# A change to a kernel

A Trainium2 kernel in raw Bass. Each change is traced through the code before it is run; then its result is given, and at the end why.

## The inputs

The reference program's inputs, by name, type and shape:

~~~text
x: float32 [8192, 128]
adj: float32 [8192, 8192]
L0_gnn_edge_index: int32 [2, 100]
L0_gnn_L: float32 [2, 2]
L0_gnn_mass: float32 [8192]
L0_gnn_evals0: float32 [64]
L0_gnn_evals1: float32 [128]
L0_gnn_diffusion_time: float32 [2, 128]
L1_gnn_Wq: float32 [128, 128]
L1_gnn_bq: float32 [128]
L1_gnn_Wk: float32 [128, 128]
L1_gnn_bk: float32 [128]
L1_gnn_Wv: float32 [128, 128]
L1_gnn_bv: float32 [128]
L1_gnn_Ws: float32 [128, 128]
L1_gnn_bs: float32 [128]
L1_gnn_Wb: float32 [384, 1]
~~~

## The kernel

This version passes the check below. Parts that the changes do not touch are left out, as marked.

~~~python
from contextlib import ExitStack
import numpy as np
import concourse.bass as bass
from concourse import mybir
F32 = mybir.dt.float32
BF16 = mybir.dt.bfloat16
U32 = mybir.dt.uint32
I32 = mybir.dt.int32
ALU = mybir.AluOpType
ACT = mybir.ActivationFunctionType
AX_X = mybir.AxisListType.X
P = 128
N = 8192
C = 128
T = N // P
V0, V1 = 64, 128
H, HC = 4, 32
BANK = 512
HALF = N // 2
NBUF = 4
EPS = 1e-5
SCALE = float(1.0 / np.sqrt(np.float32(HC)))
FAR = 1e30
CREDIT = 1
SEG = 1024
SEGS = HALF // SEG
NCAND = N // SEG * 8
SLOTS = [k - 1 for k, tiles in ((29, 1), (16, 1), (15, 1), (14, 2), (13, 4), (12, 4), (11, 7), (10, 8), (9, 9), (8, 9),
                            (7, 8), (6, 5), (5, 3), (4, 2)) for _ in range(tiles)]
assert len(SLOTS) == T and SLOTS == sorted(SLOTS, reverse=True)
FEWEST, NCLS = 4, 16
MOST = FEWEST + NCLS - 1
ROW = 260
AT_COL, AT_VAL, AT_ID = C, C + NCAND, C + 2 * NCAND
WIDE0 = [sum(SLOTS[:j]) + j for j in range(T + 1)]
RING = 3
WAYS_SLOTS = {ways: [sum(SLOTS[j % ways:j + 1:ways]) for j in range(T)] for ways in (2, RING)}
def runs(key):
    out = []
    for j in range(T):
        if j and key(j) == key(j - 1):
            out[-1][1] += 1
        else:
            out.append([j, 1])
    return out
def for_tiles(eng, body, ways, step=None, per=None):
    if ways == 2:
        parts = runs(lambda j: (SLOTS[j], SLOTS[min(j + 2, T - 1)], j >= T - 2, j < 4))
    else:
        parts = runs(lambda j: (SLOTS[j], j < 4))
    for first, tiles in parts:
        turns = tiles // ways if tiles >= 2 * ways else 0
        if turns:
            assert first >= 2 * ways
            with eng.Fori(0, turns) as turn:
                if step:
                    step.enter(turn, sum(per(first + k) for k in range(ways)))
                for k in range(ways):
                    body(first + k, turn)
                if step:
                    step.leave(turns)
        for j in range(first + ways * turns, first + tiles):
            body(j, 0)
class Steps:
    def __init__(self, eng, sem, carrier=None):
        self.eng, self.sem, self.base, self.turn, self.k, self.carrier = eng, sem, 0, None, 0, carrier
    def __call__(self, ins, carry=False):
        self.k += 1
        ins.then_inc(self.sem, 1)
        past = self.base if self.turn is None else self.turn * self.per + self.base
        self.eng.wait_ge(self.sem, past + self.k)
        if carry and self.turn is not None:
            self.eng.sem_inc(self.carrier, 1)
    def enter(self, turn, per):
        self.base += self.k
        self.turn, self.per, self.k = turn, per, 0
    def leave(self, turns):
        assert self.k == self.per, (self.k, self.per)
        self.base += turns * self.per
        self.turn, self.k = None, 0
def build_program(nc, x, adj, mass, evals0, evals1, diff_time, Wq, bq, bq_row, Wk, bk, bk_row, Wv, bv, Ws, bs, Wb, out):
    with ExitStack() as ctx:
        def sb(name, shape, dt=F32):
            return ctx.enter_context(nc.sbuf_tensor(name, shape, dt))
        def sem(name):
            return ctx.enter_context(nc.semaphore(name))
        keep = nc.dram_tensor("kept_rows", [N, 2 * C], F32, kind="Internal").ap()
        records = nc.dram_tensor("records", [N, ROW], F32, kind="Internal").ap()
        y_table = nc.dram_tensor("y_table", [N, C], F32, kind="Internal").ap()
        kv_table = nc.dram_tensor("kv_table", [N, 2 * C], F32, kind="Internal").ap()
        xsq_rows = nc.dram_tensor("xsq_rows", [N, 5 * C], F32, kind="Internal").ap()
        REC = T * ROW
# ... lines 93 to 98 left out
        adj0 = N + REC
# ... lines 100 to 102 left out
        free_at = [0]
        def carve(words):
            free_at[0] += words
            return arena[:, free_at[0] - words:free_at[0]]
        KMAX = SLOTS[0]
# ... lines 108 to 110 left out
        free_at[0] = adj0
        y_prod = [carve(SLOTS[b] * C) for b in range(2)]
        assert free_at[0] <= adj0 + N
        free_at[0] = 0
        drawn_kv = [carve((SLOTS[b] + 1) * 2 * C) for b in range(RING)]
        qk_prod = carve((KMAX + 1) * C)
        ev_prod = [carve((SLOTS[b] + 1) * C) for b in range(RING)]
        pre_all = carve(N).rearrange("p (t c) -> p t c", c=C)
        assert free_at[0] >= adj0 + N
        cols_all = carve(WIDE0[T]).bitcast(U32)
        valid_all = carve(WIDE0[T])
        lower_all = carve(WIDE0[T])
        xsqkv = [carve(5 * C) for b in range(2)]
        xsq_in = [carve(3 * C) for b in range(RING)]
        catf = [carve(3 * C) for b in range(RING)]
        out_rows = [carve(C) for b in range(RING)]
        att = carve(C)
        logits = carve((KMAX + 1) * H)
        assert free_at[0] <= 3 * N + REC
        ident = sb("ident", [P, P])
# ... lines 131 to 138 left out
        b_all = sb("b_all", [P, 4 * C])
        bq_col = sb("bq_col", [P, 1])
        bk_col = sb("bk_col", [P, 1])
        Wb_rows = sb("Wb_rows", [P, 3 * C])
        xm = [sb(f"xm{b}", [P, C]) for b in range(NBUF)]
        minus_half = sb("minus_half", [P, 1])
# ... lines 145 to 151 left out
        rstd = sb("rstd", [P, 1])
# ... lines 153 to 157 left out
        cat = sb("cat", [P, 3 * C])
# ... lines 159 to 187 left out
        top = sb("top", [P, 32])
        draw_cols = [sb(f"draw_cols{b}", [P, KMAX], U32) for b in range(2)]
        weight = [sb(f"weight{b}", [P, KMAX]) for b in range(2)]
        stats = sb("stats", [P, 6])
        mom = sb("mom", [P, 2])
        root = sb("root", [P, 1])
        mean_all = sb("mean_all", [P, T])
        var_all = sb("var_all", [P, T])
        eps_col = sb("eps_col", [P, 1])
        draw2_cols = [sb(f"draw2_cols{b}", [P, KMAX], U32) for b in range(RING)]
        draw_id = [sb(f"draw_id{b}", [P, 1], U32) for b in range(RING)]
        diag = sb("diag", [P, T])
        small = sb("small", [P, 24])
        rstd_all = sb("rstd_all", [P, T])
        NHOT = NCLS * T
        hot = junk[1][:, 0:NHOT]
        up = arena[:, adj0:adj0 + NHOT]
        place = arena[:, adj0 + NHOT:adj0 + 2 * NHOT]
        no_rows = sb("no_rows", [P, BANK], BF16)
        bank = [ctx.enter_context(nc.psum_tensor(f"bank{b}", [P, BANK], F32)) for b in range(8)]
# ... lines 208 to 242 left out
        inv_ready = sem("inv_ready")
# ... lines 244 to 249 left out
        N_CONST = 16
        N_READY = 2 * SEGS + 4 + 2 * NCLS
        carried = sem("carried")
# ... lines 253 to 270 left out
        fast_step = sem("fast_step")
# ... lines 272 to 279 left out
        rowT_psum = sem("rowT_psum")
        rowT_ready = sem("rowT_ready")
        lin_ready = sem("lin_ready")
        lin_used = sem("lin_used")
# ... lines 284 to 287 left out
        xsq_back = [sem(f"xsq_back{b}") for b in range(RING)]
        cols_back = [sem(f"cols_back{b}") for b in range(RING)]
        drawn2 = [sem(f"drawn2{b}") for b in range(RING)]
        drawn2_used = sem("drawn2_used")
        xr_copied = sem("xr_copied")
        arg_ready = sem("arg_ready")
        e_ready = sem("e_ready")
        z_ready = sem("z_ready")
        ez_ready = sem("ez_ready")
        blended = sem("blended")
        power_ready = sem("power_ready")
        final_ready = sem("final_ready")
        final_stored = [sem(f"final_stored{b}") for b in range(RING)]
        def dense_sync(sp):
            sp.wait_ge(adj_summed, 2 * T)
            with sp.Fori(0, T) as t:
                for half in range(2):
                    sp.wait_ge(turned_psum[1], (t * 8 + 4 * half - 4 if half else t * 8) + CREDIT)
                    sp.dma_start(adj_buf[half], adj[bass.ds(t * P, P), half * HALF:(half + 1) * HALF])\
                      .then_inc(block_landed[half], 16)
                sp.wait_ge(x1_ready, t + CREDIT)
                sp.dma_start(x_tile[:], x[bass.ds(t * P, P), :]).then_inc(x_landed, 16)
                sp.wait_ge(kept_ready, t + 1 + CREDIT)
                sp.dma_start(keep[bass.ds(t * P, P), :], kept[:]).then_inc(kept_stored, 16)
            sp.wait_ge(kept_stored, 16 * T + CREDIT)
            with sp.Fori(0, T) as t:
# ... lines 314 to 323 left out
        def dense_pool(pool):
            with pool.Fori(0, T) as t:
                pool.wait_ge(var_ready, t + 1)
                pool.tensor_tensor(rstd[:], moments[:, 1:2], minus_half[:], ALU.pow).then_inc(rstd_ready, 1)
            with pool.Fori(0, T) as t:
                pool.wait_ge(var2_ready, t + 1)
                pool.tensor_tensor(rstd[:], moments[:, 1:2], minus_half[:], ALU.pow).then_inc(rstd2_ready, 1)
# ... lines 331 to 351 left out
                def add_group(j):
                    pe.wait_ge(turned_sbuf[j % 2], t * 8 + (j // 2 + 1) + CREDIT)
                    for i in range(4):
                        m = 4 * j + i
                        mm = pe.matmul(bank[2][:, 0:C], turned[j % 2][:, i * P:(i + 1) * P], y_rows[:, m, :],
                                       start=m == 0, stop=m == T - 1)
                    mm.then_inc(turned_used[j % 2], 1)
                    return mm
# ... lines 360 to 389 left out
                    def add_values(j):
                        pe.wait_ge(p_sbuf[j % 2], u * 8 + (j // 2 + 1) + CREDIT)
                        for i in range(4):
                            m = 4 * j + i
                            mm = pe.matmul(bank[2][:, 0:HC], turned[j % 2][:, i * P:(i + 1) * P],
                                           v_rows[:, m, h * HC:(h + 1) * HC], start=m == 0, stop=m == T - 1)
                        mm.then_inc(p_used[j % 2], 1)
                        return mm
# ... lines 398 to 411 left out
            def normalise(src, dst, asked, given, count):
                step(dve.reduce_sum(moments[:, 0:1], src, AX_X))
                step(dve.tensor_scalar(moments[:, 0:1], moments[:, 0:1], 1.0 / C, None, ALU.mult))
                step(dve.tensor_scalar(centred[:], src, moments[:, 0:1], None, ALU.subtract))
                step(dve.scalar_tensor_tensor(out=squares[:], in0=centred[:], scalar=1.0, in1=centred[:],
                                              op0=ALU.mult, op1=ALU.mult, accum_out=moments[:, 1:2]))
                dve.tensor_scalar(moments[:, 1:2], moments[:, 1:2], 1.0 / C, EPS, ALU.mult, ALU.add).then_inc(asked, 1)
                dve.wait_ge(given, count)
                return dve.tensor_scalar(dst, centred[:], rstd[:], None, ALU.mult)
# ... lines 421 to 493 left out
        def at(first, turn, ways=2):
            return first + ways * turn
        def stored(first, turn, ways=2):
            return 16 * (first // ways) + 16 * turn
        def gathered(first, turn, ways):
            return 16 * SLOTS[first] * turn + 16 * WAYS_SLOTS[ways][first]
        def own_and_slots(first, turn, ways):
            return bass.ds(WIDE0[first] + ways * (SLOTS[first] + 1) * turn, SLOTS[first] + 1)
        def slots_of(first, turn, ways):
            return bass.ds(WIDE0[first] + 1 + ways * (SLOTS[first] + 1) * turn, SLOTS[first])
        def carry(eng, carrier, turn):
            if not isinstance(turn, int):
                eng.sem_inc(carrier, 1)
        def sparse_sync(sp):
# ... lines 508 to 512 left out
            def load_cols(first, turn):
                b, t = first % RING, at(first, turn, RING)
                if first >= RING:
                    sp.wait_ge(drawn2_used, t - (RING - 1))
                carry(sp, carried_sp, turn)
                sp.dma_start(draw2_cols[b][:, 0:SLOTS[first]], cols_all[:, slots_of(first, turn, RING)])\
                  .then_inc(cols_back[b], 16)
            def load_rows(first, turn):
                b, t = first % RING, at(first, turn, RING)
                rows = bass.ds(t * P, P)
                sp.dma_start(drawn_kv[b][:, 0:2 * C], xsq_rows[rows, 3 * C:]).then_inc(xsq_back[b], 16)
                if first >= RING:
                    sp.wait_ge(blended, t - (RING - 1))
                carry(sp, carried_sp, turn)
                sp.dma_start(xsq_in[b], xsq_rows[rows, 0:3 * C]).then_inc(xsq_back[b], 16)
            def load(first, turn):
                if first >= RING:
                    load_cols(first, turn)
                load_rows(first, turn)
# ... lines 532 to 539 left out
        def gather(pool, table, cols, s, to, done):
            pool.indirect_dma_start(out=to, out_offset=None, in_=table,
                                    in_offset=bass.IndirectOffsetOnAxis(ap=cols[:, s:s + 1], axis=0)).then_inc(done, 16)
        def scatter(pool, table, ids, of, done):
            pool.indirect_dma_start(out=table, out_offset=bass.IndirectOffsetOnAxis(ap=ids, axis=0), in_=of,
                                    in_offset=None).then_inc(done, 16)
        def sparse_pool(pool):
# ... lines 547 to 551 left out
            def store_kv(first, turn):
                p = first % 2
                pool.wait_ge(lin_used, at(first, turn) + 1)
                carry(pool, carried_pool, turn)
                scatter(pool, kv_table, draw_id[p][:], xsqkv[p][:, 3 * C:], kv_stored[p])
            def draw(first, turn):
                p = first % 2
                pool.wait_ge(draw_ready, at(first, turn) + 1)
                if first >= 2:
                    pool.wait_ge(drawn_used, at(first, turn) - 1)
                carry(pool, carried_pool, turn)
                for s in range(SLOTS[first]):
                    gather(pool, y_table, draw_cols[p], s, drawn_y[p][:, s * C:(s + 1) * C], drawn[p])
                if first >= 2:
                    store_kv(first - 2, turn)
# ... lines 567 to 569 left out
            for p in range(2):
                pool.wait_ge(kv_stored[p], 16 * (T // 2))
            def power(first, turn):
                t = at(first, turn, RING)
                pool.wait_ge(blended, t + 1)
                pool.tensor_tensor(rstd_all[:, bass.ds(t, 1)], var_all[:, bass.ds(t, 1)], minus_half[:], ALU.pow)\
                    .then_inc(power_ready, 1)
            def store_out(first, turn):
                b = first % RING
                pool.wait_ge(final_ready, at(first, turn, RING) + 1)
                carry(pool, carried_pool, turn)
                scatter(pool, out, draw_id[b][:], out_rows[b], final_stored[b])
            def draw2(first, turn):
                b = first % RING
                pool.wait_ge(cols_back[b], stored(first, turn, RING) + 16)
                carry(pool, carried_pool, turn)
                for s in range(SLOTS[first]):
                    gather(pool, kv_table, draw2_cols[b], s, drawn_kv[b][:, (s + 1) * 2 * C:(s + 2) * 2 * C], drawn2[b])
                if first >= 3:
                    power(first - 3, turn)
                if first >= 4:
                    store_out(first - 4, turn)
# ... lines 592 to 596 left out
        def sparse_scalar(act):
            def store_xsq(first, turn):
                p, t = first % 2, at(first, turn)
                act.wait_ge(lin_used, t + 1)
                act.dma_start(xsq_rows[bass.ds(t * P, P), :], xsqkv[p]).then_inc(xsq_stored[p], 16)
            def layer0(first, turn):
                t = at(first, turn)
                act.wait_ge(mean_ready, t + 1)
                act.activation(root[:], mom[:, 1:2], ACT.Sqrt, bias=eps_col[:]).then_inc(root_ready, 1)
                if first >= 1:
                    store_xsq(first - 1, turn)
                act.wait_ge(rowT_psum, t + 1)
                act.activation(x1T[:], bank[4][:, 0:P], ACT.Copy).then_inc(rowT_ready, 1)
            for_tiles(act, layer0, 2)
            store_xsq(T - 1, 0)
            def exp_z(first, turn):
                act.wait_ge(z_ready, at(first, turn, RING) + 1)
                act.activation(small[:, 20:21], small[:, 16:17], ACT.Exp, scale=-1.0).then_inc(ez_ready, 1)
            def layer1(first, turn):
                b, t = first % RING, at(first, turn, RING)
                act.wait_ge(xsq_back[b], 2 * stored(first, turn, RING) + 32)
                act.activation(catf[b][:, C:2 * C], xsq_in[b][:, C:2 * C], ACT.Copy).then_inc(xr_copied, 1)
                act.wait_ge(arg_ready, t + 1)
                e = logits[:, 0:(SLOTS[first] + 1) * H]
                act.activation(e, e, ACT.Exp).then_inc(e_ready, 1)
                if first >= 1:
                    exp_z(first - 1, turn)
            for_tiles(act, layer1, RING)
            exp_z(T - 1, 0)
        def sparse_tensor(pe):
            def layer0(first, turn):
                p, t = first % 2, at(first, turn)
                pe.wait_ge(drawn_used, t + 1)
                for s in range(SLOTS[first]):
                    pe.matmul(bank[p][:, 0:C], ident[:], y_prod[p][:, s * C:(s + 1) * C], start=s == 0, stop=False)
                pe.matmul(bank[p][:, 0:C], ident[:], rec[:, t, 0:C], start=False, stop=True).then_inc(pre_ready, 1)
                pe.wait_ge(row_ready, t + 1)
                pe.transpose(bank[4][:, 0:P], xsqkv[p][:, 0:C], ident[:]).then_inc(rowT_psum, 1)
                pe.wait_ge(rowT_ready, t + 1)
                pe.matmul(bank[6 + p][:], x1T[:], W_all[:], start=True, stop=True).then_inc(lin_ready, 1)
            for_tiles(pe, layer0, 2)
            def layer1(first, turn):
                b = first % RING
                pe.wait_ge(drawn2_used, at(first, turn, RING) + 1)
                for s in range(SLOTS[first] + 1):
                    mm = pe.matmul(bank[b][:, 0:C], ident[:], ev_prod[b][:, s * C:(s + 1) * C], start=s == 0,
                                   stop=s == SLOTS[first])
                mm.then_inc(att_ready, 1)
            for_tiles(pe, layer1, RING)
        def sparse_vector(dve):
            step = Steps(dve, fast_step, carried)
            def wide(ap, n):
                return ap.unsqueeze(2).to_broadcast([P, ap.shape[1], n])
            def over(ap, n):
                return ap.unsqueeze(1).to_broadcast([P, n, ap.shape[1]])
            def fill(first, turn):
                p, t, K = first % 2, at(first, turn), SLOTS[first]
                rounds = -(-K // 8)
                dve.wait_ge(record_back, t * 16 + 16)
                step(dve.scalar_tensor_tensor(out=codes[0][:], in0=rec[:, t, AT_VAL:AT_VAL + NCAND], scalar=0.0,
                                              in1=rec[:, t, AT_COL:AT_COL + NCAND], op0=ALU.is_gt, op1=ALU.mult))
                step(dve.scalar_tensor_tensor(out=codes[0][:], in0=rec[:, t, AT_COL:AT_COL + NCAND],
                                              scalar=rec[:, t, AT_ID + 1:AT_ID + 2], in1=codes[0][:],
                                              op0=ALU.not_equal, op1=ALU.mult), True)
                held = codes[0]
                for r in range(rounds):
                    eight = top[:, 8 * r:8 * r + 8]
                    step(dve.max(eight, held[:]), r + 1 < rounds)
                    if r + 1 < rounds:
                        rest = codes[1 + r % 2]
                        step(dve.match_replace(rest[:], eight, held[:], 0.0), True)
                        held = rest
                same = match[:, 0:K * NCAND].rearrange("p (s c) -> p s c", c=NCAND)
                step(dve.tensor_tensor(same, wide(top[:, 0:K], NCAND), over(codes[0][:], K), ALU.is_equal))
                step(dve.tensor_tensor(same, same, over(rec[:, t, AT_VAL:AT_VAL + NCAND], K), ALU.mult))
                dve.tensor_reduce(weight[p][:, 0:K], same, AX_X, ALU.add)
                at_slots = slots_of(first, turn, 2)
                dve.tensor_scalar(valid_all[:, at_slots], top[:, 0:K], 0.0, None, ALU.is_gt)
                dve.tensor_scalar(lower_all[:, at_slots], top[:, 0:K], 0.0, -FAR, ALU.is_equal, ALU.mult)
                dve.tensor_copy(id_all[:, bass.ds(t, 1)], rec[:, t, AT_ID:AT_ID + 1])
                step(dve.tensor_scalar(draw_cols[p][:, 0:K], top[:, 0:K], 1.0, 0.0, ALU.subtract, ALU.max))
                dve.tensor_copy(cols_all[:, at_slots], draw_cols[p][:, 0:K]).then_inc(draw_ready, 1)
            def weigh_y(first, turn):
                p, t, K = first % 2, at(first, turn), SLOTS[first]
                dve.wait_ge(drawn[p], gathered(first, turn, 2))
                dve.tensor_tensor(y_prod[p][:, 0:K * C].rearrange("p (s c) -> p s c", c=C),
                                  drawn_y[p][:, 0:K * C].rearrange("p (s c) -> p s c", c=C),
                                  wide(weight[p][:, 0:K], C), ALU.mult).then_inc(drawn_used, 1)
            def measure(first, turn):
                dve.wait_ge(pre_ready, at(first, turn) + 1)
                carry(dve, carried, turn)
                step(dve.bn_stats(stats[:], bank[first % 2][:, 0:C]), True)
                dve.bn_aggr(mom[:], stats[:]).then_inc(mean_ready, 1)
            def take_lin(first, turn):
                p, t = first % 2, at(first, turn)
                dve.wait_ge(lin_ready, t + 1)
                if first >= 2:
                    dve.wait_ge(kv_stored[p], stored(first, turn))
                dve.tensor_copy(draw_id[p][:], id_all[:, bass.ds(t, 1)])
                dve.tensor_tensor(xsqkv[p][:, C:], bank[6 + p][:], b_all[:], ALU.add).then_inc(lin_used, 1)
            def normalise_x1(first, turn):
                p, t = first % 2, at(first, turn)
                dve.wait_ge(root_ready, t + 1)
                if first >= 2:
                    dve.wait_ge(xsq_stored[p], stored(first, turn))
                step(dve.reciprocal(rstd[:], root[:]))
                dve.tensor_scalar(xsqkv[p][:, 0:C], bank[p][:, 0:C], mom[:, 0:1], rstd[:], ALU.subtract, ALU.mult)\
                   .then_inc(row_ready, 1)
            def layer0(first, turn):
                weigh_y(first, turn)
                if first + 2 < T:
                    fill(first + 2, turn)
                measure(first, turn)
                if first >= 1:
                    take_lin(first - 1, turn)
                normalise_x1(first, turn)
            for t in range(T):
                dve.scalar_tensor_tensor(out=rec[:, t, 0:C], in0=y_rows[:, t, :], scalar=diag[:, t:t + 1],
                                         in1=rec[:, t, 0:C], op0=ALU.mult, op1=ALU.add).then_inc(own_added, 1)
            dve.wait_ge(y_stored, 16 * 4)
            dve.wait_ge(own_added, T)
            dve.memset(valid_all, 1.0)
            step(dve.memset(lower_all, 0.0))
            fill(0, 0)
            fill(1, 0)
            for_tiles(dve, layer0, 2, step, lambda first: 6 + 2 * -(-SLOTS[first + 2] // 8))
            take_lin(T - 1, 0)
            def score(first, turn):
                b, K = first % RING, SLOTS[first] + 1
                at_slots = own_and_slots(first, turn, RING)
                dve.wait_ge(drawn2[b], gathered(first, turn, RING))
                dve.wait_ge(xsq_back[b], 2 * stored(first, turn, RING) + 32)
                kv = drawn_kv[b][:, 0:K * 2 * C].rearrange("p (s c) -> p s c", c=2 * C)
                qk = qk_prod[:, 0:K * C]
                step(dve.tensor_tensor(qk.rearrange("p (s c) -> p s c", c=C), kv[:, :, 0:C],
                                       over(xsq_in[b][:, 2 * C:], K), ALU.mult))
                lg = logits[:, 0:K * H]
                lg3 = lg.rearrange("p (s h) -> p s h", h=H)
                lgT = lg.rearrange("p (s h) -> p h s", h=H)
                step(dve.tensor_reduce(lg, qk.rearrange("p (x c) -> p x c", c=HC), AX_X, ALU.add))
                step(dve.scalar_tensor_tensor(out=lg3, in0=lg3, scalar=SCALE, in1=wide(lower_all[:, at_slots], H),
                                              op0=ALU.mult, op1=ALU.add))
                step(dve.tensor_reduce(small[:, 0:H], lgT, AX_X, ALU.max))
                dve.tensor_tensor(lg3, lg3, over(small[:, 0:H], K), ALU.subtract).then_inc(arg_ready, 1)
            def weigh_v(first, turn):
                b, t, K = first % RING, at(first, turn, RING), SLOTS[first] + 1
                kv = drawn_kv[b][:, 0:K * 2 * C].rearrange("p (s c) -> p s c", c=2 * C)
                lg3 = logits[:, 0:K * H].rearrange("p (s h) -> p s h", h=H)
                dve.wait_ge(e_ready, t + 1)
                step(dve.tensor_tensor(lg3, lg3, wide(valid_all[:, own_and_slots(first, turn, RING)], H), ALU.mult))
                dve.tensor_tensor(
                    ev_prod[b][:, 0:K * C].rearrange("p (s h c) -> p s h c", h=H, c=HC),
                    kv[:, :, C:].rearrange("p s (h c) -> p s h c", c=HC),
                    lg3.unsqueeze(3).to_broadcast([P, K, H, HC]), ALU.mult).then_inc(drawn2_used, 1)
                step(dve.tensor_reduce(small[:, 4:8], lg3.rearrange("p s h -> p h s"), AX_X, ALU.add))
                step(dve.scalar_tensor_tensor(out=small[:, 8:12], in0=small[:, 4:8], scalar=0.0, in1=small[:, 4:8],
                                              op0=ALU.is_equal, op1=ALU.add))
                dve.reciprocal(small[:, 12:16], small[:, 8:12]).then_inc(inv_ready, 1)
            def gate(first, turn):
                b, t = first % RING, at(first, turn, RING)
                dve.wait_ge(inv_ready, t + 1)
                dve.wait_ge(att_ready, t + 1)
                step(dve.tensor_tensor(catf[b][:, 0:C].rearrange("p (c h) -> p h c", h=H),
                                       bank[b][:, 0:C].rearrange("p (h c) -> p h c", h=H),
                                       wide(small[:, 12:16], HC), ALU.mult))
                dve.wait_ge(xr_copied, t + 1)
                step(dve.tensor_tensor(catf[b][:, 2 * C:], catf[b][:, 0:C], catf[b][:, C:2 * C], ALU.subtract))
                dve.scalar_tensor_tensor(out=cat[:], in0=catf[b], scalar=1.0, in1=Wb_rows[:], op0=ALU.mult,
                                         op1=ALU.mult, accum_out=small[:, 16:17]).then_inc(z_ready, 1)
            def blend(first, turn):
                b, t = first % RING, at(first, turn, RING)
                dve.wait_ge(ez_ready, t + 1)
                step(dve.tensor_scalar(small[:, 21:22], small[:, 20:21], 1.0, None, ALU.add))
                step(dve.reciprocal(small[:, 22:23], small[:, 21:22]))
                step(dve.scalar_tensor_tensor(out=att, in0=catf[b][:, 2 * C:], scalar=small[:, 22:23],
                                              in1=catf[b][:, 0:C], op0=ALU.mult, op1=ALU.subtract))
                step(dve.tensor_tensor(pre_all[:, t, :], xsq_in[b][:, 0:C], att, ALU.subtract), True)
                step(dve.bn_stats(stats[:], pre_all[:, t, :]), True)
                step(dve.bn_aggr(mom[:], stats[:]))
                dve.tensor_copy(mean_all[:, bass.ds(t, 1)], mom[:, 0:1])
                dve.tensor_scalar(var_all[:, bass.ds(t, 1)], mom[:, 1:2], EPS, None, ALU.add).then_inc(blended, 1)
            def finish(first, turn):
                b, t = first % RING, at(first, turn, RING)
                dve.wait_ge(power_ready, t + 1)
                if first >= RING:
                    dve.wait_ge(final_stored[b], stored(first, turn, RING))
                dve.tensor_copy(draw_id[b][:], id_all[:, bass.ds(t, 1)])
                dve.tensor_scalar(out_rows[b], pre_all[:, t, :], mean_all[:, bass.ds(t, 1)],
                                  rstd_all[:, bass.ds(t, 1)], ALU.subtract, ALU.mult).then_inc(final_ready, 1)
            def layer1(first, turn):
                score(first, turn)
                if first >= 1:
                    gate(first - 1, turn)
                weigh_v(first, turn)
                if first >= 1:
                    blend(first - 1, turn)
                if first >= 3:
                    finish(first - 3, turn)
            for_tiles(dve, layer1, RING, step, lambda first: 15)
            gate(T - 1, 0)
            finish(T - 3, 0)
            blend(T - 1, 0)
            finish(T - 2, 0)
            finish(T - 1, 0)
        block = ctx.enter_context(nc.Block())
        @block.sync
# ... lines 803 to 816 left out
            def load_block(h, g, b):
                rows = bass.ds((g * NBUF + b) * P, P)
                sp.dma_start(adj_buf[b], adj[rows, h * HALF:(h + 1) * HALF]).then_inc(adj_landed[b], 16)
# ... lines 820 to 874 left out
            def file(h, g, b):
                t = g * NBUF + b
                pool.wait_ge(cand_ready, g * NBUF + (h * T + b + 1))
                pool.sem_inc(carried_pool, 1)
                at = h * SEGS * 8
                step(pool.tensor_copy(cand_float[:], cand_col[b][:]))
                step(pool.tensor_tensor(rec[:, t, AT_COL + at:AT_COL + at + SEGS * 8], cand_float[:], seg_start[h][:],
                                        ALU.add))
                pool.tensor_copy(rec[:, t, AT_VAL + at:AT_VAL + at + SEGS * 8], cand_val[b][:]).then_inc(cand_used, 1)
# ... lines 884 to 900 left out
            def weigh(g, b):
                t = g * NBUF + b
                act.activation(xm[b][:], rec[:, t, 0:C], ACT.Copy, scale=mass_sb[:, bass.ds(t, 1)])\
                   .then_inc(xm_ready, 1)
            def count(h, g, b):
                t = g * NBUF + b
                act.wait_ge(adj_landed[b], g * 16 + 16 * (h * (T // NBUF) + 1))
                done = g * NBUF + (h * T + b)
                if h or b or not isinstance(g, int):
                    act.wait_ge(counted, done)
                act.activation(junk[0], adj_buf[b], ACT.Sign, accum_out=n_pos[:, h, bass.ds(t, 1)])
                act.activation(junk[1], adj_buf[b], ACT.Relu, scale=-1.0, accum_out=n_neg[:, h, bass.ds(t, 1)])\
                   .then_inc(counted, 1)
# ... lines 914 to 940 left out
            def add_block(h, g, b, first, last):
                pe.wait_ge(adj_landed[b], g * 16 + 16 * (h * (T // NBUF) + 1))
                pe.wait_ge(xm_ready, g * NBUF + (h * T + b + 1))
                for k in range(8):
                    if h and first:
                        pe.wait_ge(y_scaled, k + 1)
                    mm = pe.matmul(bank[k][:], xm[b][:], adj_buf[b][:, k * BANK:(k + 1) * BANK],
                                   start=first, stop=last)
                mm.then_inc(adj_summed, 1)
# ... lines 950 to 984 left out
        def _(dve):
# ... lines 986 to 1034 left out
            NB = NCLS * T // BANK
# ... lines 1036 to 1072 left out
_INS = ["x", "adj", "L0_gnn_mass", "L0_gnn_evals0", "L0_gnn_evals1", "L0_gnn_diffusion_time",
        "L1_gnn_Wq", "L1_gnn_bq", "L1_gnn_bq_row", "L1_gnn_Wk", "L1_gnn_bk", "L1_gnn_bk_row", "L1_gnn_Wv", "L1_gnn_bv",
        "L1_gnn_Ws", "L1_gnn_bs", "L1_gnn_Wb"]
def kernel(**inputs):
# ... lines 1077 to 1083 left out
    for name in _INS:
# ... lines 1085 to 1089 left out
        args.append(nc.dram_tensor(f"in_{name}_dram", a.shape, _mybir.dt.from_np(a.dtype), kind="ExternalInput").ap())
    args.append(nc.dram_tensor("out_dram", (N, C), F32, kind="ExternalOutput").ap())
# ... lines 1092 to 1095 left out
~~~

## The check

Each version is built for the chip and then run in the instruction-level simulator with its race detector on. The run must end, and the outputs must be finite and agree with the reference within bounds. A version can fail by a data race, a semaphore race, a deadlock, NaN or inf, wrong values, a read of memory that it has not written, or a refusal by the build. The simulator fills memory that was never written with NaN and refuses most reads of bytes that still belong to an earlier tile.

## Change 1, to the kernel above

~~~diff
--- before.py
+++ after.py
@@ -71,6 +71,13 @@
         self.eng.wait_ge(self.sem, past + self.k)
         if carry and self.turn is not None:
             self.eng.sem_inc(self.carrier, 1)
+    def mark(self, ins):
+        self.k += 1
+        ins.then_inc(self.sem, 1)
+        return self.k
+    def need(self, place):
+        past = self.base if self.turn is None else self.turn * self.per + self.base
+        self.eng.wait_ge(self.sem, past + place)
     def enter(self, turn, per):
         self.base += self.k
         self.turn, self.per, self.k = turn, per, 0
@@ -115,14 +122,12 @@
         drawn_kv = [carve((SLOTS[b] + 1) * 2 * C) for b in range(RING)]
         qk_prod = carve((KMAX + 1) * C)
         ev_prod = [carve((SLOTS[b] + 1) * C) for b in range(RING)]
-        pre_all = carve(N).rearrange("p (t c) -> p t c", c=C)
-        assert free_at[0] >= adj0 + N
+        free_at[0] = max(free_at[0], adj0 + N)
         cols_all = carve(WIDE0[T]).bitcast(U32)
-        valid_all = carve(WIDE0[T])
         lower_all = carve(WIDE0[T])
         xsqkv = [carve(5 * C) for b in range(2)]
-        xsq_in = [carve(3 * C) for b in range(RING)]
-        catf = [carve(3 * C) for b in range(RING)]
+        rows_in = [carve(4 * C) for b in range(RING)]
+        summed = [carve(C) for b in range(RING)]
         out_rows = [carve(C) for b in range(RING)]
         att = carve(C)
         logits = carve((KMAX + 1) * H)
@@ -191,14 +196,13 @@
         stats = sb("stats", [P, 6])
         mom = sb("mom", [P, 2])
         root = sb("root", [P, 1])
-        mean_all = sb("mean_all", [P, T])
-        var_all = sb("var_all", [P, T])
+        mean_var = [sb(f"mean_var{b}", [P, 2]) for b in range(RING)]
+        inv_root = [sb(f"inv_root{b}", [P, 1]) for b in range(RING)]
         eps_col = sb("eps_col", [P, 1])
         draw2_cols = [sb(f"draw2_cols{b}", [P, KMAX], U32) for b in range(RING)]
         draw_id = [sb(f"draw_id{b}", [P, 1], U32) for b in range(RING)]
         diag = sb("diag", [P, T])
         small = sb("small", [P, 24])
-        rstd_all = sb("rstd_all", [P, T])
         NHOT = NCLS * T
         hot = junk[1][:, 0:NHOT]
         up = arena[:, adj0:adj0 + NHOT]
@@ -289,10 +293,10 @@
         cols_back = [sem(f"cols_back{b}") for b in range(RING)]
         drawn2 = [sem(f"drawn2{b}") for b in range(RING)]
         drawn2_used = sem("drawn2_used")
-        xr_copied = sem("xr_copied")
         arg_ready = sem("arg_ready")
         e_ready = sem("e_ready")
         z_ready = sem("z_ready")
+        aggregated = sem("aggregated")
         ez_ready = sem("ez_ready")
         blended = sem("blended")
         power_ready = sem("power_ready")
@@ -524,7 +528,7 @@
                 if first >= RING:
                     sp.wait_ge(blended, t - (RING - 1))
                 carry(sp, carried_sp, turn)
-                sp.dma_start(xsq_in[b], xsq_rows[rows, 0:3 * C]).then_inc(xsq_back[b], 16)
+                sp.dma_start(rows_in[b][:, C:], xsq_rows[rows, 0:3 * C]).then_inc(xsq_back[b], 16)
             def load(first, turn):
                 if first >= RING:
                     load_cols(first, turn)
@@ -570,9 +574,9 @@
             for p in range(2):
                 pool.wait_ge(kv_stored[p], 16 * (T // 2))
             def power(first, turn):
-                t = at(first, turn, RING)
-                pool.wait_ge(blended, t + 1)
-                pool.tensor_tensor(rstd_all[:, bass.ds(t, 1)], var_all[:, bass.ds(t, 1)], minus_half[:], ALU.pow)\
+                b = first % RING
+                pool.wait_ge(blended, at(first, turn, RING) + 1)
+                pool.tensor_tensor(inv_root[b][:], mean_var[b][:, 1:2], minus_half[:], ALU.pow)\
                     .then_inc(power_ready, 1)
             def store_out(first, turn):
                 b = first % RING
@@ -613,14 +617,11 @@
                 act.wait_ge(z_ready, at(first, turn, RING) + 1)
                 act.activation(small[:, 20:21], small[:, 16:17], ACT.Exp, scale=-1.0).then_inc(ez_ready, 1)
             def layer1(first, turn):
-                b, t = first % RING, at(first, turn, RING)
-                act.wait_ge(xsq_back[b], 2 * stored(first, turn, RING) + 32)
-                act.activation(catf[b][:, C:2 * C], xsq_in[b][:, C:2 * C], ACT.Copy).then_inc(xr_copied, 1)
-                act.wait_ge(arg_ready, t + 1)
+                if first >= 1:
+                    exp_z(first - 1, turn)
+                act.wait_ge(arg_ready, at(first, turn, RING) + 1)
                 e = logits[:, 0:(SLOTS[first] + 1) * H]
                 act.activation(e, e, ACT.Exp).then_inc(e_ready, 1)
-                if first >= 1:
-                    exp_z(first - 1, turn)
             for_tiles(act, layer1, RING)
             exp_z(T - 1, 0)
         def sparse_tensor(pe):
@@ -631,7 +632,7 @@
                     pe.matmul(bank[p][:, 0:C], ident[:], y_prod[p][:, s * C:(s + 1) * C], start=s == 0, stop=False)
                 pe.matmul(bank[p][:, 0:C], ident[:], rec[:, t, 0:C], start=False, stop=True).then_inc(pre_ready, 1)
                 pe.wait_ge(row_ready, t + 1)
-                pe.transpose(bank[4][:, 0:P], xsqkv[p][:, 0:C], ident[:]).then_inc(rowT_psum, 1)
+                pe.transpose(bank[4][:, 0:P], xsqkv[p][:, 2 * C:3 * C], ident[:]).then_inc(rowT_psum, 1)
                 pe.wait_ge(rowT_ready, t + 1)
                 pe.matmul(bank[6 + p][:], x1T[:], W_all[:], start=True, stop=True).then_inc(lin_ready, 1)
             for_tiles(pe, layer0, 2)
@@ -671,7 +672,6 @@
                 step(dve.tensor_tensor(same, same, over(rec[:, t, AT_VAL:AT_VAL + NCAND], K), ALU.mult))
                 dve.tensor_reduce(weight[p][:, 0:K], same, AX_X, ALU.add)
                 at_slots = slots_of(first, turn, 2)
-                dve.tensor_scalar(valid_all[:, at_slots], top[:, 0:K], 0.0, None, ALU.is_gt)
                 dve.tensor_scalar(lower_all[:, at_slots], top[:, 0:K], 0.0, -FAR, ALU.is_equal, ALU.mult)
                 dve.tensor_copy(id_all[:, bass.ds(t, 1)], rec[:, t, AT_ID:AT_ID + 1])
                 step(dve.tensor_scalar(draw_cols[p][:, 0:K], top[:, 0:K], 1.0, 0.0, ALU.subtract, ALU.max))
@@ -693,14 +693,18 @@
                 if first >= 2:
                     dve.wait_ge(kv_stored[p], stored(first, turn))
                 dve.tensor_copy(draw_id[p][:], id_all[:, bass.ds(t, 1)])
-                dve.tensor_tensor(xsqkv[p][:, C:], bank[6 + p][:], b_all[:], ALU.add).then_inc(lin_used, 1)
+                dve.tensor_tensor(xsqkv[p].rearrange("p (a c) -> p a c", c=C)[:, 0:2, :],
+                                  bank[6 + p][:, 0:2 * C].rearrange("p (a c) -> p a c", c=C),
+                                  b_all[:, 0:2 * C].rearrange("p (a c) -> p a c", c=C), ALU.add)
+                dve.tensor_tensor(xsqkv[p][:, 3 * C:], bank[6 + p][:, 2 * C:], b_all[:, 2 * C:], ALU.add)\
+                   .then_inc(lin_used, 1)
             def normalise_x1(first, turn):
                 p, t = first % 2, at(first, turn)
                 dve.wait_ge(root_ready, t + 1)
                 if first >= 2:
                     dve.wait_ge(xsq_stored[p], stored(first, turn))
                 step(dve.reciprocal(rstd[:], root[:]))
-                dve.tensor_scalar(xsqkv[p][:, 0:C], bank[p][:, 0:C], mom[:, 0:1], rstd[:], ALU.subtract, ALU.mult)\
+                dve.tensor_scalar(xsqkv[p][:, 2 * C:3 * C], bank[p][:, 0:C], mom[:, 0:1], rstd[:], ALU.subtract, ALU.mult)\
                    .then_inc(row_ready, 1)
             def layer0(first, turn):
                 weigh_y(first, turn)
@@ -715,88 +719,129 @@
                                          in1=rec[:, t, 0:C], op0=ALU.mult, op1=ALU.add).then_inc(own_added, 1)
             dve.wait_ge(y_stored, 16 * 4)
             dve.wait_ge(own_added, T)
-            dve.memset(valid_all, 1.0)
             step(dve.memset(lower_all, 0.0))
             fill(0, 0)
             fill(1, 0)
             for_tiles(dve, layer0, 2, step, lambda first: 6 + 2 * -(-SLOTS[first + 2] // 8))
             take_lin(T - 1, 0)
-            def score(first, turn):
-                b, K = first % RING, SLOTS[first] + 1
-                at_slots = own_and_slots(first, turn, RING)
+            def layer1(first, turn):
+                b, t, K = first % RING, at(first, turn, RING), SLOTS[first] + 1
+                gated, blended_now = first >= 1, first >= 2
                 dve.wait_ge(drawn2[b], gathered(first, turn, RING))
                 dve.wait_ge(xsq_back[b], 2 * stored(first, turn, RING) + 32)
                 kv = drawn_kv[b][:, 0:K * 2 * C].rearrange("p (s c) -> p s c", c=2 * C)
                 qk = qk_prod[:, 0:K * C]
-                step(dve.tensor_tensor(qk.rearrange("p (s c) -> p s c", c=C), kv[:, :, 0:C],
-                                       over(xsq_in[b][:, 2 * C:], K), ALU.mult))
                 lg = logits[:, 0:K * H]
                 lg3 = lg.rearrange("p (s h) -> p s h", h=H)
                 lgT = lg.rearrange("p (s h) -> p h s", h=H)
-                step(dve.tensor_reduce(lg, qk.rearrange("p (x c) -> p x c", c=HC), AX_X, ALU.add))
-                step(dve.scalar_tensor_tensor(out=lg3, in0=lg3, scalar=SCALE, in1=wide(lower_all[:, at_slots], H),
-                                              op0=ALU.mult, op1=ALU.add))
-                step(dve.tensor_reduce(small[:, 0:H], lgT, AX_X, ALU.max))
+                multiplied = step.mark(dve.tensor_tensor(
+                    qk.rearrange("p (s c) -> p s c", c=C), kv[:, :, 0:C], over(rows_in[b][:, 2 * C:3 * C], K), ALU.mult))
+                if blended_now:
+                    one_more = add_one(t - 2)
+                step.need(multiplied)
+                dotted = step.mark(dve.tensor_reduce(lg, qk.rearrange("p (x c) -> p x c", c=HC), AX_X, ALU.add))
+                if blended_now:
+                    step.need(one_more)
+                    inverted = invert()
+                if gated:
+                    scaled = scale_out(first - 1, turn)
+                if blended_now:
+                    step.need(inverted)
+                    mixed = mix(first - 2)
+                step.need(dotted)
+                masked = step.mark(dve.scalar_tensor_tensor(
+                    out=lg3, in0=lg3, scalar=SCALE, in1=wide(lower_all[:, own_and_slots(first, turn, RING)], H),
+                    op0=ALU.mult, op1=ALU.add))
+                if gated:
+                    step.need(scaled)
+                    less = take_off(first - 1)
+                step.need(masked)
+                most = step.mark(dve.tensor_reduce(small[:, 0:H], lgT, AX_X, ALU.max))
+                if blended_now:
+                    step.need(mixed)
+                    whole = add_x1(first - 2)
+                step.need(most)
                 dve.tensor_tensor(lg3, lg3, over(small[:, 0:H], K), ALU.subtract).then_inc(arg_ready, 1)
-            def weigh_v(first, turn):
-                b, t, K = first % RING, at(first, turn, RING), SLOTS[first] + 1
-                kv = drawn_kv[b][:, 0:K * 2 * C].rearrange("p (s c) -> p s c", c=2 * C)
-                lg3 = logits[:, 0:K * H].rearrange("p (s h) -> p s h", h=H)
+                if gated:
+                    step.need(less)
+                    sum_z(first - 1)
+                if blended_now:
+                    step.need(whole)
+                    spread = measure_out(first - 2, turn)
                 dve.wait_ge(e_ready, t + 1)
-                step(dve.tensor_tensor(lg3, lg3, wide(valid_all[:, own_and_slots(first, turn, RING)], H), ALU.mult))
                 dve.tensor_tensor(
                     ev_prod[b][:, 0:K * C].rearrange("p (s h c) -> p s h c", h=H, c=HC),
                     kv[:, :, C:].rearrange("p s (h c) -> p s h c", c=HC),
                     lg3.unsqueeze(3).to_broadcast([P, K, H, HC]), ALU.mult).then_inc(drawn2_used, 1)
-                step(dve.tensor_reduce(small[:, 4:8], lg3.rearrange("p s h -> p h s"), AX_X, ALU.add))
-                step(dve.scalar_tensor_tensor(out=small[:, 8:12], in0=small[:, 4:8], scalar=0.0, in1=small[:, 4:8],
-                                              op0=ALU.is_equal, op1=ALU.add))
-                dve.reciprocal(small[:, 12:16], small[:, 8:12]).then_inc(inv_ready, 1)
-            def gate(first, turn):
+                total = step.mark(dve.tensor_reduce(small[:, 4:8], lgT, AX_X, ALU.add))
+                if blended_now:
+                    step.need(spread)
+                    aggregate(first - 2, turn)
+                step.need(total)
+                dve.reciprocal(small[:, 12:16], small[:, 4:8]).then_inc(inv_ready, 1)
+                if blended_now:
+                    add_eps(first - 2, turn)
+                if first >= 3:
+                    finish(first - 3, turn)
+            def add_one(t):
+                dve.wait_ge(ez_ready, t + 1)
+                return step.mark(dve.tensor_scalar(small[:, 21:22], small[:, 20:21], 1.0, None, ALU.add))
+            def invert():
+                return step.mark(dve.reciprocal(small[:, 22:23], small[:, 21:22]))
+            def scale_out(first, turn):
                 b, t = first % RING, at(first, turn, RING)
                 dve.wait_ge(inv_ready, t + 1)
                 dve.wait_ge(att_ready, t + 1)
-                step(dve.tensor_tensor(catf[b][:, 0:C].rearrange("p (c h) -> p h c", h=H),
-                                       bank[b][:, 0:C].rearrange("p (h c) -> p h c", h=H),
-                                       wide(small[:, 12:16], HC), ALU.mult))
-                dve.wait_ge(xr_copied, t + 1)
-                step(dve.tensor_tensor(catf[b][:, 2 * C:], catf[b][:, 0:C], catf[b][:, C:2 * C], ALU.subtract))
-                dve.scalar_tensor_tensor(out=cat[:], in0=catf[b], scalar=1.0, in1=Wb_rows[:], op0=ALU.mult,
-                                         op1=ALU.mult, accum_out=small[:, 16:17]).then_inc(z_ready, 1)
-            def blend(first, turn):
-                b, t = first % RING, at(first, turn, RING)
-                dve.wait_ge(ez_ready, t + 1)
-                step(dve.tensor_scalar(small[:, 21:22], small[:, 20:21], 1.0, None, ALU.add))
-                step(dve.reciprocal(small[:, 22:23], small[:, 21:22]))
-                step(dve.scalar_tensor_tensor(out=att, in0=catf[b][:, 2 * C:], scalar=small[:, 22:23],
-                                              in1=catf[b][:, 0:C], op0=ALU.mult, op1=ALU.subtract))
-                step(dve.tensor_tensor(pre_all[:, t, :], xsq_in[b][:, 0:C], att, ALU.subtract), True)
-                step(dve.bn_stats(stats[:], pre_all[:, t, :]), True)
-                step(dve.bn_aggr(mom[:], stats[:]))
-                dve.tensor_copy(mean_all[:, bass.ds(t, 1)], mom[:, 0:1])
-                dve.tensor_scalar(var_all[:, bass.ds(t, 1)], mom[:, 1:2], EPS, None, ALU.add).then_inc(blended, 1)
+                return step.mark(dve.tensor_tensor(rows_in[b][:, 0:C].rearrange("p (c h) -> p h c", h=H),
+                                                   bank[b][:, 0:C].rearrange("p (h c) -> p h c", h=H),
+                                                   wide(small[:, 12:16], HC), ALU.mult))
+            def take_off(first):
+                rows = rows_in[first % RING]
+                return step.mark(dve.tensor_tensor(rows[:, 2 * C:3 * C], rows[:, 0:C], rows[:, C:2 * C], ALU.subtract))
+            def sum_z(first):
+                dve.scalar_tensor_tensor(out=cat[:], in0=rows_in[first % RING][:, 0:3 * C], scalar=1.0, in1=Wb_rows[:],
+                                         op0=ALU.mult, op1=ALU.mult, accum_out=small[:, 16:17]).then_inc(z_ready, 1)
+            def mix(first):
+                rows = rows_in[first % RING]
+                return step.mark(dve.scalar_tensor_tensor(out=att, in0=rows[:, 2 * C:3 * C], scalar=small[:, 22:23],
+                                                          in1=rows[:, 0:C], op0=ALU.mult, op1=ALU.subtract))
+            def add_x1(first):
+                b = first % RING
+                return step.mark(dve.tensor_tensor(summed[b], rows_in[b][:, 3 * C:], att, ALU.subtract))
+            def measure_out(first, turn):
+                return step.mark(dve.bn_stats(stats[:], summed[first % RING]))
+            def aggregate(first, turn):
+                carry(dve, carried, turn)
+                dve.bn_aggr(mean_var[first % RING][:], stats[:]).then_inc(aggregated, 1)
+            def add_eps(first, turn):
+                var = mean_var[first % RING][:, 1:2]
+                dve.wait_ge(aggregated, at(first, turn, RING) + 1)
+                dve.tensor_scalar(var, var, EPS, None, ALU.add).then_inc(blended, 1)
             def finish(first, turn):
                 b, t = first % RING, at(first, turn, RING)
                 dve.wait_ge(power_ready, t + 1)
                 if first >= RING:
                     dve.wait_ge(final_stored[b], stored(first, turn, RING))
                 dve.tensor_copy(draw_id[b][:], id_all[:, bass.ds(t, 1)])
-                dve.tensor_scalar(out_rows[b], pre_all[:, t, :], mean_all[:, bass.ds(t, 1)],
-                                  rstd_all[:, bass.ds(t, 1)], ALU.subtract, ALU.mult).then_inc(final_ready, 1)
-            def layer1(first, turn):
-                score(first, turn)
-                if first >= 1:
-                    gate(first - 1, turn)
-                weigh_v(first, turn)
-                if first >= 1:
-                    blend(first - 1, turn)
-                if first >= 3:
-                    finish(first - 3, turn)
-            for_tiles(dve, layer1, RING, step, lambda first: 15)
-            gate(T - 1, 0)
-            finish(T - 3, 0)
-            blend(T - 1, 0)
-            finish(T - 2, 0)
+                dve.tensor_scalar(out_rows[b], summed[b], mean_var[b][:, 0:1], inv_root[b][:], ALU.subtract, ALU.mult)\
+                   .then_inc(final_ready, 1)
+            def close(gate, blend):
+                if gate is not None:
+                    step.need(scale_out(gate, 0))
+                    step.need(take_off(gate))
+                step.need(add_one(blend))
+                if gate is not None:
+                    sum_z(gate)
+                step.need(invert())
+                step.need(mix(blend))
+                step.need(add_x1(blend))
+                step.need(measure_out(blend, 0))
+                aggregate(blend, 0)
+                add_eps(blend, 0)
+                finish(blend - 1, 0)
+            for_tiles(dve, layer1, RING, step, lambda first: 12)
+            close(T - 1, T - 2)
+            close(None, T - 1)
             finish(T - 1, 0)
         block = ctx.enter_context(nc.Block())
         @block.sync
~~~

### Trace

1. Hunks in diff order.
 - `Steps` gains `mark` (count and increment) and `need` (wait only).
 - Arena: `pre_all` and `valid_all` go. `cols_all` starts at `max(free_at, adj0+N)`. `rows_in` (4C) and `summed` (C) replace `xsq_in` and `catf`.
 - `mean_var[3]` and `inv_root[3]` replace the T-wide statistics.
 - Semaphore `xr_copied` goes, `aggregated` comes.
 - SP loads `rows_in[b][:, C:]`.
 - Pool `power` uses the ring buffers.
 - ACT drops the copy and runs `exp_z(first-1)` before the exp of the logits.
 - PE transposes `xsqkv` columns 2C:3C.
 - `fill` drops its valid write; `take_lin` becomes two adds; `normalise_x1` writes 2C:3C.
 - DVE layer 1 is interleaved, blending tile t-2, with `close` as tail and 12 steps per tile.

2. Arena. drawn_kv is (29+16+15)*256 = 15360, qk_prod 3712, ev_prod 7680, together 26752. adj0+N = 8192+16640+8192 = 33024. WIDE0[T] = 543+64 = 607. Then 2*607 + 1280 + 1536 + 384 + 384 + 128 + 116 ends at 38066, below 41216. `cols_all` moves from 34944 to 33024. The arena's other views there are in left-out lines, so their last use cannot be checked.

3. Is the row layout consistent? PSUM holds s,q,k,v. s,q go to xsqkv 0:2C, x1 to 2C:3C, k,v to 3C:. `rows_in` therefore holds out, s, q, x1. The score reads 2C:3C (q), `take_off` computes 0:C minus C:2C into 2C:3C, and `add_x1` reads 3C:. `sum_z` sees out, s, out-s, the former `catf` order. The transpose reads x1. Values agree.

4. Does `take_lin` overwrite a row in flight? Its first add carries no increment. The XSQ store of that parity was awaited by `normalise_x1` for the same tile one call earlier, and the KV store by its own wait. The second add follows on the strict FIFO DVE queue and increments `lin_used`. No gap.

5. Is dropping `valid_all` safe? The own slot keeps `lower_all` 0, so the maximum is that of a real logit. An empty slot holds about -1e30, whose exp is 0. After subtracting the maximum the total is at least about 1, so `reciprocal(small[:, 4:8])` stays finite.

6. Step count: multiplied 1, one_more 2, dotted 3, inverted 4, scaled 5, mixed 6, masked 7, less 8, most 9, whole 10, spread 11, total 12. This matches `lambda first: 12`; a loop turn of three tiles holds 36. Loops begin at first >= 6, so all guards hold. Every increment comes from DVE in order, so a wait on place 1 after place 2 is issued is still met only once place 1 is done.

7. DVE and ACT. Tile 0: no `exp_z`; arg_ready 1, e_ready 1. Tile 1: DVE raises arg_ready 2, then z_ready 1, then waits e_ready 2; ACT takes z_ready 1, then arg_ready 2. Tile 30: `add_one(28)` waits ez_ready 29; `sum_z(29)` then overwrites small 16, already read by `exp_z(28)`. ACT writes small 20 for tile 29 only after z_ready 30, behind `add_one(28)`. No cycle and no overlap.

8. Ring reuse. SP loading tile 30 waits blended 28, meaning tile 27, raised at the end of layer1(29), after `add_x1(27)`. DVE layer1(30) then needs that load, which waits on nothing later. `summed[0]` for tile 27 is written in layer1(29); `finish(24)` read it in layer1(27). `mean_var[0]` and `inv_root[0]` follow the same order through power_ready and blended. Bank 0 of tile 27 is read in layer1(28), before PE's tile 30 starts. `ev_prod` reuse is covered by att_ready.

9. Pool. draw2(30) gathers first, then `power(27)` waits blended 28 from layer1(29), then `store_out(26)` waits final_ready 27, also from layer1(29). DVE `finish(27)` in layer1(30) needs power_ready 28. This flows. Tail: `close(63, 62)` raises blended 63 before `finish(61)`; `close(None, 63)` raises blended 64 before `finish(62)`. The finish order keeps its former relation to blend(63). The Pool tail is left out.

10. Same-engine reads after writes. The Trainium skill (VectorE) says DRAIN does not make one safe. att: need(mixed). summed: need(whole). stats: need(spread). mean_var: the `aggregated` wait. small 21 and 22: need(one_more), need(inverted). small 4:8: need(total). All are closed.

11. Operands: `mean_var[b][:, 1:2]` is SBUF on Pool, and each DVE add in `take_lin` has one PSUM input. Both are legal.

12. Wait carriers. In looped DVE code, a register-valued wait ahead of `max`, `match_replace`, `bn_stats` or `bn_aggr` is always followed by `sem_inc(carried)`. `measure` has `carry(dve, carried, turn)` before `bn_stats`; `fill` passes True before max and match_replace; the old blend passed True before both `bn_stats` and `bn_aggr`. Ordinary tensor instructions take no carrier. Does the new code keep this? `aggregate` does. `measure_out(first, turn)` does not: `step.need(whole)` waits at turn*36+base+place, and the next instruction is `bn_stats`, with no `sem_inc` between. `turn` goes unused there, while `add_x1` and `mix`, needing none, take none.

13. Can another instruction carry that wait? `sum_z` precedes the need, so the wait falls directly on `bn_stats`. In unrolled tiles the value is constant and the convention asks for nothing; in any looped run it is a register. The Trainium skill does not say which instructions accept such a wait, so this rests on the code's own consistent usage.

14. Weighing. Data order, counts, layout and progress all close. The one departure is the uncarried register wait on `bn_stats`, which would be met at build time before any value exists. The forecast is a build refusal, with real doubt, since the rule is inferred. Should it pass, the riskiest access is the reload of `rows_in[b][:, C:]`, closed by `sp.wait_ge(blended, t - (RING - 1))`.

Verdict before the run: the build refuses it (chance of passing: 45 in 100).

### Result

The version passed the check.

## Why change 1 passed

A near version failed with a data race:

~~~text
RaceCondition: Single-core race (core 0)
WRITE(small) without proper synchronization with prior op READ(small) which is DVE instruction #3661, but this WRITE is only synchronized with DVE instructions through #3660.
Prior Instruction I-14848 : DVE TensorScalarPtr wait:S[ez_ready]>=63 out=[dt.float32@small_set+21:[[24, 128], [1, 1]]] in=[dt.float32@small_set+20:[[24, 128], [1, 1]], 1] op0=AluOpType.add reverse0=False op1=AluOpType.bypass reverse1=False apply_transpose=False is_tensor_scalar_addr=False is_scalar_tensor_tensor=False is_tensor_tensor_scan=False negate_second_output=False  update:S[fast_step]++1
[cut]
~~~

From that version to this one:

~~~diff
--- before.py
+++ after.py
@@ -830,6 +830,7 @@
                     step.need(scale_out(gate, 0))
                     step.need(take_off(gate))
+                step.need(add_one(blend))
+                if gate is not None:
                     sum_z(gate)
-                step.need(add_one(blend))
                 step.need(invert())
                 step.need(mix(blend))
~~~

It holds because ACT's write of `small[:, 20:21]` for one tile is kept behind DVE's read of it for the tile before. `exp_z` waits only on `z_ready`, which `sum_z` raises. The rule, from the code and the message, is that `add_one` of the older tile must complete before `sum_z` of the newer one can signal.

In `layer1`, `step.need(one_more)` comes before `sum_z(first - 1)`. In the tail, `close(T - 1, T - 2)` has `step.need(add_one(blend))` ahead of `sum_z(gate)`. `add_one(62)` reads column 20 before `z_ready` reaches 64, so `exp_z(63)` cannot overwrite it early.

The near version issued `sum_z(gate)` first. Its message names the prior read: a DVE add, input `small_set+20`, output `small_set+21`, `wait:S[ez_ready]>=63`, which is `add_one(62)`. The unsynchronised WRITE is covered only through #3660, one instruction before that read; #3660 is likely `sum_z(63)`. The writer is cut from the message, but it is likely `exp_z(63)`, the only printed ACT write to column 20 left. Moving `step.need(add_one(blend))` above `sum_z(gate)`, with a second `if gate is not None:` between them, restores the order. What the race would do to values was not run.

On a chip. No chip run of this version is shown, and a pass in the simulator leaves that open.

The trace in hindsight. Step 14 went wrong. Steps 12 and 13 rightly found `step.need(whole)` directly before `bn_stats` without a `sem_inc`, but step 14 turned a habit of the code into a build refusal. The build accepted the version. The printed code already showed register-valued waits directly before instructions without a carrier, as in `act.wait_ge(lin_used, t + 1)` before `act.dma_start`. That did not settle `bn_stats`, but it made the habit weak evidence for a refusal.

Step 7 reached the right hazard, column 20 behind `add_one(28)`, but only for a loop tile. Step 9 followed the tail for `blended` and `finish` and never checked `sum_z(gate)` against `add_one(blend)` in `close`. Step 14 then named the reload of `rows_in` as the riskiest access. The hand-ordered tail was the easier place to break. The counts in steps 2 and 6 stand.

To carry over. When a software-pipelined loop gets a hand-written tail, check in the tail too that the last read of a single shared column completes before the signal that lets another engine rewrite it. A habit seen around some instructions is not a build rule.
